# A change to a kernel

A Trainium2 kernel in raw Bass. Each change is traced through the code before it is run; then its result is given, and at the end why.

## The inputs

From the reference program:

~~~python
kernel_name = 'mk_seq_preln_d2_jaxref_r8_6b8b0d'
~~~

The reference program's inputs, by name, type and shape:

~~~text
L0_attn_x: float32 [4, 512, 128]
L0_attn_Wd_q_w: float32 [128, 64]
L0_attn_Wd_q_b: float32 [64]
L0_attn_Wu_q_w: float32 [64, 128]
L0_attn_Wu_q_b: float32 [128]
L0_attn_Wq_r_w: float32 [64, 128]
L0_attn_Wq_r_b: float32 [128]
L0_attn_Wk_r_w: float32 [128, 128]
L0_attn_Wk_r_b: float32 [128]
L0_attn_Wd_kv_w: float32 [128, 64]
L0_attn_Wd_kv_b: float32 [64]
L0_attn_Wu_k_w: float32 [64, 128]
L0_attn_Wu_k_b: float32 [128]
L0_attn_Wu_v_w: float32 [64, 128]
L0_attn_Wu_v_b: float32 [128]
L0_attn_Wo_w: float32 [128, 128]
L0_attn_Wo_b: float32 [128]
L0_ffn_Wqkv: float32 [6, 128, 3072]
L0_ffn_q_scale: float32 [6, 64]
L0_ffn_k_scale: float32 [6, 64]
L0_ffn_Wo: float32 [6, 1024, 128]
L0_ffn_ln_g: float32 [6, 128]
L0_ffn_ln_b: float32 [6, 128]
L0_ffn_W1: float32 [6, 128, 682]
L0_ffn_b1: float32 [6, 682]
L0_ffn_W2: float32 [6, 341, 128]
L0_ffn_b2: float32 [6, 128]
L1_attn_wq: float32 [128, 128]
L1_attn_bq: float32 [128]
L1_attn_wk: float32 [128, 128]
L1_attn_bk: float32 [128]
L1_attn_wv: float32 [128, 128]
L1_attn_bv: float32 [128]
L1_attn_wo: float32 [128, 128]
L1_attn_bo: float32 [128]
L1_ffn_gate_w: float32 [16, 128]
L1_ffn_w1: float32 [16, 128, 512]
L1_ffn_w2: float32 [16, 512, 128]
~~~

## The kernel

This version passes the check below. Parts that the changes do not touch are left out, as marked.

~~~python
from contextlib import ExitStack
import concourse.bass as bass
from concourse import mybir
import numpy as np
F32 = mybir.dt.float32
BF16 = mybir.dt.bfloat16
U32 = mybir.dt.uint32
I32 = mybir.dt.int32
ALU = mybir.AluOpType
ACT = mybir.ActivationFunctionType
AX = mybir.AxisListType
P = 128
BATCH, SEQ = 4, 512
TILES = SEQ // P
TOKENS = BATCH * SEQ
NT = TOKENS // P
EPS = 1e-5
AH, AD = 16, 8
# ... lines 19 to 24 stand in the diff
INNER = LH * LD
# ... lines 26 to 31 stand in the diff
SLOTS = NE * CAP
class Chain:
    def __init__(self, eng, sem, start):
        self.eng, self.sem, self.value = eng, sem, start
    def link(self, ins):
        ins.then_inc(self.sem, 1)
        self.value = self.value + 1
        self.eng.wait_ge(self.sem, self.value)
def build(nc, I, out):
    with ExitStack() as ctx:
        def sb(name, shape, dt=F32):
            return ctx.enter_context(nc.sbuf_tensor(name, shape, dt))
        def sem(name):
            return ctx.enter_context(nc.semaphore(name))
        bank = ctx.enter_context(nc.psum_tensor("bank", [P, 8, 512], F32))
        xT = sb("xT", [P, BATCH, SEQ])
        zT = sb("zT", [P, BATCH, SEQ])
# ... lines 49 to 59 stand in the diff
        maskr = sb("maskr", [P, 512], BF16)
        moe_c = sb("moe_c", [P, 3, NE])
        wdq = sb("wdq", [P, 64])
        wdkv = sb("wdkv", [P, 64])
        wuq = sb("wuq", [64, P])
# ... lines 65 to 72 left out
        bias = sb("bias", [P, 16])
        wqkv = sb("wqkv", [P, 3 * INNER])
        wol = sb("wol", [P, PAIRS, P])
        w1 = sb("w1", [P, 2 * FF])
        w2 = sb("w2", [P, 3, P])
        lb = sb("lb", [P, 10])
        qks = sb("qks", [P, 2, LD])
        rotCl = sb("rotCl", [P, TILES, 2 * LD])
# ... lines 81 to 88 stand in the diff
        xf = sb("xf", [P, SEQ])
        kD = sb("kD", [P, 2, PAIRS, 2, WIN + P])
        qT = sb("qT", [P, 2, PAIRS, P])
        vbuf = sb("vbuf", [P, 4096])
        vD = vbuf[:, :].rearrange("p (w c r d) -> p w c r d", w=4, c=PAIRS, r=2)
# ... lines 94 to 123 stand in the diff
        yo = big[0:HC, 0, 0:512].rearrange("p (a c d) -> p a c d", a=2, c=2)
        gat = qT[:, :, :, :].rearrange("p a b d -> p (a b) d")
        fin = big[:, 3, :].rearrange("p (a d) -> p a d", d=P)
        disp = nc.dram_tensor("dispatch_rows", (SLOTS + TOKENS, P), F32, kind="Internal").ap()
        yrow = nc.dram_tensor("expert_rows", (SLOTS, P), F32, kind="Internal").ap()
        ld_x, ld_c, ld_w = sem("ld_x"), sem("ld_c"), sem("ld_w")
        init, zeros_set, settled, masks_set = sem("init"), sem("zeros_set"), sem("settled"), sem("masks_set")
        x_tr, x_in = sem("x_tr"), sem("x_in")
        ln_mean, ln_c, ln_sq, ln_var, ln_r, ln_i, ln_out = (
# ... lines 133 to 142 stand in the diff
        l_xs, l_qk, l_v, l_sq, l_vc, l_qn, l_rb = (
            sem(n) for n in ("l_xs", "l_qk", "l_v", "l_sq", "l_vc", "l_qn", "l_rb"))
        l_ra, l_yq, l_yk, l_tr, l_trc, l_s, l_e, l_p = (
            sem(n) for n in ("l_ra", "l_yq", "l_yk", "l_tr", "l_trc", "l_s", "l_e", "l_p"))
        l_pt, l_ptc, l_pv, l_on, l_ot, l_oc, l_wo, l_res, l_xf, l_fn = (
            sem(n) for n in ("l_pt", "l_ptc", "l_pv", "l_on", "l_ot", "l_oc", "l_wo", "l_res", "l_xf", "l_fn"))
        f_h, f_g, f_hd, f_y = sem("f_h"), sem("f_g"), sem("f_hd"), sem("f_y")
        m_lg, m_sh, m_ex, m_oh, m_cum, m_ch, m_idx = (
            sem(n) for n in ("m_lg", "m_sh", "m_ex", "m_oh", "m_cum", "m_ch", "m_idx"))
        m_tk, m_tkc, m_zero, m_sc, m_xd = (sem(n) for n in ("m_tk", "m_tkc", "m_zero", "m_sc", "m_xd"))
        m_w, m_yo = [[sem(f"{n}{j}") for j in range(2)] for n in ("m_w", "m_yo")]
        m_d, m_dc, m_h, m_hc, m_y, m_yc, m_g = (
            sem(n) for n in ("m_d", "m_dc", "m_h", "m_hc", "m_y", "m_yc", "m_g"))
        m_xo, m_fin, m_out = sem("m_xo"), sem("m_fin"), sem("m_out")
# ... lines 157 to 167 left out
        def ln_centre(dve, k, src, b0):
            dve.wait_ge(ln_mean, k + 1)
            dve.tensor_tensor(xc[:, :], src, bank[:, b0, :], ALU.subtract).then_inc(ln_c, 1)
        def ln_scale(dve, k, dst):
            dve.wait_ge(ln_r, k + 1)
            dve.reciprocal(sqn[:, :], rstd[:, :]).then_inc(ln_i, 1)
            dve.wait_ge(ln_i, k + 1)
            dve.tensor_tensor(dst, xc[:, :], sqn[:, :], ALU.mult).then_inc(ln_out, 1)
        def ln_vector(dve, k, src, dst, b0, b1):
            ln_centre(dve, k, src, b0)
            ln_scale(dve, k, dst)
        def ln_scalar(act, k, b1):
            act.wait_ge(ln_c, k + 1)
            act.activation(sqn[:, :], xc[:, :], ACT.Square).then_inc(ln_sq, 1)
            act.wait_ge(ln_var, k + 1)
# ... lines 183 to 189 stand in the diff
        def col(name):
            return I[name].rearrange("(p o) -> p o", o=1)
        gw = sb("gw", [P, NE])
        weight_loads = [
            (wdq[:, :], I["L0_attn_Wd_q_w"]), (wdkv[:, :], I["L0_attn_Wd_kv_w"]),
            (wuq[:, :], I["L0_attn_Wu_q_w"]), (wuk[:, :], I["L0_attn_Wu_k_w"]), (wuv[:, :], I["L0_attn_Wu_v_w"]),
            (wqr[:, 0, :], I["L0_attn_Wq_r_w"]), (wqr[:, 1, :], I["wqr_swapped"]),
            (wkr[:, 0, :], I["L0_attn_Wk_r_w"]), (wkr[:, 1, :], I["wkr_swapped"]),
            (wo[:, 0, :], I["L0_attn_Wo_w"]), (wo[:, 1, :], I["wo_t"]),
            (wq1[:, 0, :], I["wq_t"]), (wq1[:, 1, :], I["wq_swapped"]),
            (wk1[:, 0, :], I["wk_t"]), (wk1[:, 1, :], I["wk_swapped"]), (wv1[:, :], I["wv_t"]),
            (bias[0:64, 0:1], col("L0_attn_Wd_q_b")), (bias[0:64, 1:2], col("L0_attn_Wd_kv_b")),
# ... lines 202 to 212 left out
        SEED, LAYER0, ATT1, MOE0 = BATCH, 2 * BATCH, (2 + DEPTH) * BATCH, (3 + DEPTH) * BATCH
        LDQ, LDF = 3 * 16, 13 * 16
        @block.sync
        def _(sp):
            sp.dma_start(ident[:, :], I["c_ident"]).then_inc(ld_x, 16)
            sp.dma_start(big[:, 0, :].rearrange("p (a d) -> p a d", d=P), xrows).then_inc(ld_x, 16)
            for dst, src in const_loads + weight_loads:
                sp.dma_start(dst, src).then_inc(ld_c, 16)
            sp.wait_ge(zeros_set, 1)
            for j in range(5):
                sp.dma_start(disp[j * 512:(j + 1) * 512, :].rearrange("(p r) d -> p (r d)", r=4),
                             oTl[:, 0, :]).then_inc(m_zero, 16)
            def load_layer(l, first):
                if not first:
                    sp.wait_ge(l_v, l * (4 * TILES * BATCH))
                    settle(sp)
                    sp.wait_ge(l_qk, l * (TILES * BATCH))
                    settle(sp)
                sp.dma_start(wqkv[:, :], I["L0_ffn_Wqkv"][l, :, :]).then_inc(ld_qkv, 16)
                if not first:
                    sp.wait_ge(l_tab, l * 3)
                    settle(sp)
                for j, name in enumerate(("L0_ffn_q_scale", "L0_ffn_k_scale")):
                    sp.dma_start(qks[:, j, :], I[name][l, :].rearrange("(o d) -> o d", o=1).broadcast_to([P, LD])).then_inc(ld_qkv, 16)
                if not first:
                    sp.wait_ge(l_wo, l * BATCH)
                sp.dma_start(wol[:, :, :], I["L0_ffn_Wo"][l, :, :].rearrange("(a p) d -> p a d", p=P)).then_inc(ld_f, 16)
                if not first:
                    sp.wait_ge(step_done, l * BATCH + LAYER0 + 1)
                sp.dma_start(w1[:, :], I["L0_ffn_W1"][l, :, :]).then_inc(ld_f, 16)
                sp.dma_start(w2[:, 0:2, :], I["L0_ffn_W2"][l, 0:256, :].rearrange("(a p) d -> p a d", p=P)).then_inc(ld_f, 16)
                sp.dma_start(w2[0:FCH[2][1], 2, :], I["L0_ffn_W2"][l, 256:FF, :]).then_inc(ld_f, 16)
                for j, name in enumerate(("L0_ffn_ln_g", "L0_ffn_ln_b", "L0_ffn_b2")):
                    sp.dma_start(lb[:, j:j + 1], I[name][l, :].rearrange("(p o) -> p o", o=1)).then_inc(ld_f, 16)
                for j in range(6):
                    c0, n = FCH[j % 3]
                    c0 += FF * (j // 3)
                    sp.dma_start(lb[0:n, 3 + j:4 + j], I["L0_ffn_b1"][l, c0:c0 + n].rearrange("(p o) -> p o", o=1)).then_inc(ld_f, 16)
# ... lines 251 to 256 stand in the diff
                    sp.wait_ge(m_y, e - 1)
                sp.dma_start(ew1[:, e % 2, :], I["L1_ffn_w1"][e]).then_inc(m_w[e % 2], 16)
                sp.dma_start(ew2[:, e % 2, :, :], I["L1_ffn_w2"][e].rearrange("(f p) d -> p f d", p=P)).then_inc(m_w[e % 2], 16)
            sp.wait_ge(m_fin, 4)
            sp.dma_start(out.rearrange("a (c p) d -> p (a c) d", p=P), fin).then_inc(m_out, 16)
# ... lines 262 to 276 stand in the diff
            pool.wait_ge(step_done, LAYER0 + 1)
            pool.memset(vbuf[:, :], 0.0).then_inc(zeros_set, 1)
            pool.sem_inc(l_trs, 1)
            with pool.Fori(0, DEPTH) as l:
                pool.wait_ge(l_tab, l * 3 + 3)
                settle(pool)
                with pool.Fori(0, BATCH) as b:
                    for i in range(TILES):
# ... lines 285 to 291 left out
                        pool.tensor_tensor(r4[:, :, :, 0:h], q4[:, :, :, h:], tab[:, :, :, 0:h], ALU.mult).then_inc(l_rb, 1)
                        pool.tensor_tensor(r4[:, :, :, h:], q4[:, :, :, 0:h], tab[:, :, :, h:], ALU.mult).then_inc(l_rb, 1)
                        pool.wait_ge(l_ra, T + 1)
                        pool.wait_ge(l_rb, 2 * T + 2)
                        pool.tensor_tensor(rotB[:, INNER:], rotA[:, INNER:], rotB[:, INNER:], ALU.add).then_inc(l_yk, 1)
                        if i + 1 < TILES:
                            pool.wait_ge(l_trc, 3 * T + 3)
# ... lines 299 to 304 stand in the diff
            pool.wait_ge(m_tkc, 4)
            for i in range(NT):
                pool.indirect_dma_start(disp, bass.IndirectOffsetOnAxis(ap=idx[:, 0, i:i + 1], axis=0),
                                        xtok[:, i, :], None).then_inc(m_sc, 16)
# ... lines 309 to 320 left out
        def _(pe):
# ... lines 322 to 329 left out
            def attention(a):
                base = ATT1 if a else 0
                with pe.Fori(0, BATCH) as b:
                    k, n = base + b, a * BATCH + b
                    pe.wait_ge(step_done, k + 1)
                    ln_tensor(pe, k, xT[:, b, :], 0, 1)
                    pe.wait_ge(ln_out, k + 1)
                    if a == 0:
                        pe.matmul(bank[0:64, 2, :], wdq[:, :], xn[:, :], start=True, stop=True).then_inc(a_lat, 1)
                        pe.matmul(bank[0:64, 3, :], wdkv[:, :], xn[:, :], start=True, stop=True).then_inc(a_lat, 1)
# ... lines 340 to 346 left out
                        pe.matmul(bank[:, 3, :], wkr[:, 1, :], xn[:, :], start=True, stop=True).then_inc(a_k, 1)
# ... lines 348 to 351 left out
                    else:
                        pe.matmul(bank[:, 5, :], wq1[:, 0, :], xn[:, :], start=True, stop=True)
                        pe.matmul(bank[:, 6, :], wq1[:, 1, :], xn[:, :], start=True, stop=True).then_inc(a_q, 1)
                        pe.matmul(bank[:, 2, :], wk1[:, 0, :], xn[:, :], start=True, stop=True)
                        pe.matmul(bank[:, 3, :], wk1[:, 1, :], xn[:, :], start=True, stop=True).then_inc(a_k, 1)
                        for c in range(TILES):
# ... lines 358 to 389 stand in the diff
                    for u in range(UNITS):
                        if u + 1 < UNITS:
                            scores_t(2 * u + 2)
                            scores_t(2 * u + 3)
                        j, kt = divmod(u, TILES)
                        pe.wait_ge(a_p, n * PAIRQ + 2 * u + 2)
# ... lines 396 to 402 stand in the diff
                    pe.wait_ge(a_oc, HG * (n + 1))
                    for qt in range(TILES):
                        for j in range(HG):
                            t = pe.transpose(bank[:, qt, j * P:(j + 1) * P], oU[:, j, qt * P:(qt + 1) * P], ident[:, :])
                        t.then_inc(a_ob, 1)
                    for qt in range(TILES):
                        pe.wait_ge(a_on, n * TILES + qt + 1)
                        pe.transpose(bank[:, 4, qt * P:(qt + 1) * P], on[:, qt % 2, :], ident[:, :]).then_inc(a_ot, 1)
# ... lines 411 to 413 left out
            with pe.Fori(0, BATCH) as b:
                k = SEED + b
                pe.wait_ge(step_done, k + 1)
                ln_tensor(pe, k, xT[:, b, :], 0, 1)
            def tiles(l, b, tail):
# ... lines 419 to 463 left out
                def scores(i):
# ... lines 465 to 467 left out
                    for a in range(2):
                        pe.matmul(bank[:, 4 + a, :], maskw[:, min(i, 1), :], maskr[:, :], start=True, stop=False,
                                  skip_group_check=True)
# ... lines 471 to 474 left out
                    for c in range(PAIRS):
                        for w in range(4):
                            m = pe.matmul(bank[32 * w:32 * w + 32, 4 + c // 4, (c % 4) * P:(c % 4 + 1) * P],
                                          qT[:, i % 2, c, w * WIN:(w + 1) * WIN],
                                          kD[:, i % 2, c, :, w * WIN:(w + 2) * WIN], start=False, stop=True,
                                          tile_position=(0, 32 * w), skip_group_check=True)
# ... lines 481 to 510 left out
                if tail:
                    pe.wait_ge(step_done, LAYER0 + it)
# ... lines 513 to 544 left out
            def ffn_in(it):
                pe.wait_ge(l_fn, it + 1)
                for j in range(2):
                    c0, n = FCH[j]
                    pe.matmul(bank[0:n, 2 * j, :], w1[:, FF + c0:FF + c0 + n], xn[:, :], start=True, stop=True).then_inc(f_h, 1)
                    pe.matmul(bank[0:n, 2 * j + 1, :], w1[:, c0:c0 + n], xn[:, :], start=True, stop=True).then_inc(f_h, 1)
            def ffn_in_last(it):
                c0, n = FCH[2]
                pe.wait_ge(f_hd, 3 * it + 1)
                pe.matmul(bank[0:n, 0, :], w1[:, FF + c0:FF + c0 + n], xn[:, :], start=True, stop=True).then_inc(f_h, 1)
                pe.matmul(bank[0:n, 1, :], w1[:, c0:c0 + n], xn[:, :], start=True, stop=True).then_inc(f_h, 1)
# ... lines 556 to 561 left out
            with pe.Fori(0, DEPTH) as l:
                pe.wait_ge(ld_qkv, l * LDQ + LDQ)
                pe.wait_ge(zeros_set, 2)
                pe.wait_ge(step_done, l * BATCH + LAYER0 + 1)
# ... lines 566 to 580 left out
            with pe.Fori(0, BATCH) as b:
                k = MOE0 + b
                pe.wait_ge(step_done, k + 1)
                ln_tensor(pe, k, xT[:, b, :], 0, 1)
            pe.wait_ge(step_done, MOE0 + BATCH + 1)
            zf = zT[:, :, :].rearrange("p b t -> p (b t)")
            for i in range(NT):
                m = pe.matmul(bank[:, 2, i * NE:(i + 1) * NE], zf[:, i * P:(i + 1) * P], gw[:, :], start=True, stop=True)
            m.then_inc(m_lg, 1)
            for i in range(NT):
# ... lines 591 to 598 stand in the diff
            def bring(e):
                if e >= 2:
                    pe.wait_ge(m_dc, e - 1)
                for c in range(2):
                    t = pe.transpose(bank[:, e % 2, c * HC:(c + 1) * HC], xd[:, 2 * e + c, :], ident[0:HC, 0:HC])
# ... lines 604 to 631 left out
        def _(act):
            def attention(a):
                base = ATT1 if a else 0
                with act.Fori(0, BATCH) as b:
                    k, n = base + b, a * BATCH + b
                    act.wait_ge(step_done, k + 1)
                    ln_scalar(act, k, 1)
                    if a == 0:
                        act.wait_ge(a_lat, 2 * n + 1)
                        act.activation(cq, bank[0:64, 2, :], ACT.Identity, bias=bias[0:64, 0:1]).then_inc(a_latc, 1)
                        act.wait_ge(a_lat, 2 * n + 2)
                        act.activation(ckv, bank[0:64, 3, :], ACT.Identity, bias=bias[0:64, 1:2]).then_inc(a_latc, 1)
                    act.wait_ge(a_v, n + 1)
# ... lines 645 to 650 stand in the diff
                        if u >= 2:
                            act.wait_ge(a_pv, n * UNITS + u - 1)
                        q = 2 * (i % 3)
                        act.activation(pT[:, u % 2, 2 * half:2 * half + 2, :], bank[:, q:q + 2, :], ACT.Exp).then_inc(a_p, 1)
                    act.wait_ge(a_ot, (n + 1) * TILES)
                    act.activation(oT, bank[:, 4, :], ACT.Identity,
                                   bias=bias[:, 8 + 6 * a:9 + 6 * a]).then_inc(a_otc, 1)
            for b in range(BATCH):
# ... lines 659 to 667 stand in the diff
            def tiles(l, b, tail):
                it = l * BATCH + b
                if tail:
                    act.wait_ge(l_v, 4 * TILES * it)
                    settle(act)
                act.activation(xs[0:64, WIN:], zT[0:64, b, :], ACT.Copy).then_inc(l_xs, 1)
# ... lines 674 to 677 left out
                def values(i):
                    T = it * TILES + i
                    for w in range(4):
                        act.wait_ge(l_v, 4 * T + w + 1)
                        for r in range(2):
                            act.activation(vD[64 * r:64 * r + 64, w, :, r, :],
                                           bank[64 * r:64 * r + 64, 6 + w % 2, :].rearrange("p (c d) -> p c d", d=LD),
                                           ACT.Copy).then_inc(l_vc, 1)
# ... lines 686 to 691 left out
                for i in range(TILES):
                    T = it * TILES + i
                    act.wait_ge(l_tr, 2 * T + 1)
                    act.activation(qT[:, i % 2, :, :], bank[:, 4:6, :].rearrange("p a (c t) -> p (a c) t", t=P), ACT.Copy).then_inc(l_trc, 1)
                    act.wait_ge(l_tr, 2 * T + 2)
                    settle(act)
                    for r in range(2):
                        act.activation(kD[64 * r:64 * r + 64, i % 2, :, r, WIN:],
                                       bank[64 * r:64 * r + 64, 6:8, :].rearrange("p a (c t) -> p (a c) t", t=P), ACT.Copy).then_inc(l_trc, 1)
# ... lines 701 to 706 left out
                    act.activation(sc[:, 1, :], sc[:, 0, :], ACT.Exp, scale=8.0).then_inc(l_p, 1)
                    act.wait_ge(l_pt, T + 1)
                    act.activation(sc[:, 3, :], bank[:, 6:8, :].rearrange("p a t -> p (a t)"), ACT.Copy).then_inc(l_ptc, 1)
# ... lines 710 to 716 left out
                    act.activation(oTl[:, :, i * P:(i + 1) * P],
                                   bank[:, 6:8, :].rearrange("p a (c t) -> p (a c) t", t=P), ACT.Copy).then_inc(l_oc, 1)
            def shift_half(it, b):
                act.wait_ge(l_res, it + 1)
                settle(act)
                act.activation(xf[0:64, :], zT[0:64, b, :], ACT.Copy).then_inc(l_xf, 1)
            def gate(it, j):
                n = FCH[j][1]
                act.wait_ge(f_h, 6 * it + 2 * j + 1)
                act.activation(gates[0:n, j, :], bank[0:n, 2 * (j % 2), :], ACT.Gelu, bias=lb[0:n, 6 + j:7 + j]).then_inc(f_g, 1)
            with act.Fori(0, DEPTH) as l:
                act.wait_ge(zeros_set, 2)
                act.wait_ge(step_done, l * BATCH + LAYER0 + 1)
# ... lines 730 to 741 left out
            with act.Fori(0, BATCH) as b:
                act.wait_ge(step_done, MOE0 + b + 1)
                ln_scalar(act, MOE0 + b, 1)
            act.wait_ge(m_tk, 1)
            for q in range(4):
                act.activation(xtok[:, 4 * q:4 * q + 4, :], bank[:, 3 + q, :].rearrange("p (a d) -> p a d", d=P), ACT.Copy).then_inc(m_tkc, 1)
            act.wait_ge(m_sh, 1)
            act.activation(rt[:, 1, :], rt[:, 0, :], ACT.Exp).then_inc(m_ex, 1)
# ... lines 750 to 762 left out
        def _(dve):
            NEWTON = 2 + 3 * 3
            def inverse_root(ch, out, s):
                u = small[:, 5, :]
                ch.link(dve.tensor_scalar(s, s, 1e-24, None, ALU.max))
                ch.link(dve.tensor_scalar(out.bitcast(I32), s.bitcast(I32), -0.5, float(0x5F3759DF), ALU.mult, ALU.add))
                for _ in range(3):
                    ch.link(dve.scalar_tensor_tensor(out=u, in0=s, scalar=-0.5, in1=out, op0=ALU.mult, op1=ALU.mult))
                    ch.link(dve.tensor_tensor(u, u, out, ALU.mult))
                    ch.link(dve.scalar_tensor_tensor(out=out, in0=u, scalar=1.5, in1=out, op0=ALU.add, op1=ALU.mult))
            def attention(a):
                base = ATT1 if a else 0
                with dve.Fori(0, BATCH) as b:
# ... lines 776 to 819 stand in the diff
                    for qt in range(TILES):
                        dve.wait_ge(a_ob, n * TILES + qt + 1)
                        o4 = bank[:, qt, :].rearrange("p (j g e) -> p j g e", j=HG, g=4)
                        r3 = rinv[:, qt * AH:(qt + 1) * AH].rearrange("p (j g) -> p j g", j=HG)
                        dve.reciprocal(r3, o4[:, :, :, AD]).then_inc(a_rc, 1)
# ... lines 825 to 831 stand in the diff
                                             in1=xT[:, b, :], op0=ALU.add, op1=ALU.add).then_inc(step_done, 1)
            dve.wait_ge(ld_c, LOADED)
# ... lines 834 to 840 stand in the diff
            with dve.Fori(0, BATCH) as b:
                k = SEED + b
                dve.wait_ge(step_done, k + 1)
                ln_vector(dve, k, xT[:, b, :], zT[:, b, :], 0, 1)
                dve.wait_ge(ln_out, k + 1)
                dve.memset(tick[:, :], 0.0).then_inc(step_done, 1)
            ss, nrm = small[:, 0, :], small[:, 1, :]
            mx, den, rden = small[:, 2, 0:LH], small[:, 3, 0:LH], small[:, 4, 0:LH]
            def tiles(l, b, tail):
# ... lines 850 to 853 left out
                dve.tensor_copy(xs[64:P, WIN + 1:], zT[64:P, b, 0:SEQ - 1]).then_inc(l_xs, 1)
                def norm(i):
                    T = it * TILES + i
                    ch = Chain(dve, l_chr, T * (NEWTON + 1))
# ... lines 858 to 860 left out
                    dve.tensor_tensor(qn.rearrange("p (h d) -> p h d", d=LD),
                                      bank[:, 0:4, :].rearrange("p a (h d) -> p (a h) d", d=LD),
                                      nrm.unsqueeze(2).broadcast_to([P, 2 * LH, LD]), ALU.mult).then_inc(l_qn, 1)
                def rotate_1(i):
# ... lines 865 to 868 left out
                    dve.tensor_tensor(rotA.rearrange("p (a h d) -> p a h d", a=2, h=LH), qn.rearrange("p (a h d) -> p a h d", a=2, h=LH),
                                      rotCl[:, i, :].rearrange("p (a d) -> p a d", a=2).unsqueeze(2).broadcast_to([P, 2, LH, LD]),
                                      ALU.mult).then_inc(l_ra, 1)
                def rotate_2(i):
# ... lines 873 to 875 left out
                    dve.tensor_tensor(rotB[:, 0:INNER], rotA[:, 0:INNER], rotB[:, 0:INNER], ALU.add).then_inc(l_yq, 1)
                def softmax(i):
                    T = it * TILES + i
                    ch = Chain(dve, l_chs, T * 3)
# ... lines 880 to 882 left out
                    dve.tensor_tensor(sc[:, 0, :].rearrange("p (h j) -> p h j", j=64), s3,
                                      mx.unsqueeze(2).broadcast_to([P, LH, 64]), ALU.subtract).then_inc(l_e, 1)
                def sums(i):
                    T = it * TILES + i
                    ch = Chain(dve, l_chs, T * 3 + 1)
# ... lines 888 to 890 left out
                def normalise(i):
                    T = it * TILES + i
                    dve.wait_ge(l_pv, T + 1)
                    dve.tensor_tensor(sc[:, 2, :].rearrange("p (h d) -> p h d", d=LD),
                                      bank[:, 4:6, :].rearrange("p a (h d) -> p (a h) d", d=LD),
                                      rden.unsqueeze(2).broadcast_to([P, LH, LD]), ALU.mult).then_inc(l_on, 1)
# ... lines 897 to 923 left out
            def residual(it, b):
                dve.wait_ge(l_wo, it + 1)
                dve.tensor_tensor(zT[:, b, :], bank[:, 4, :], zT[:, b, :], ALU.add).then_inc(l_res, 1)
                dve.wait_ge(l_res, it + 1)
                settle(dve)
                dve.tensor_copy(xf[64:P, 1:], zT[64:P, b, 0:SEQ - 1]).then_inc(l_xf, 1)
# ... lines 930 to 946 left out
            with dve.Fori(0, DEPTH) as l:
# ... lines 948 to 953 left out
                for lo in range(2):
                    o, s = (slice(0, h), slice(h, LD)) if lo == 0 else (slice(h, LD), slice(0, h))
                    dve.tensor_tensor(rotSl[:, :, :].rearrange("p c (a d) -> p c a d", a=2)[:, :, :, o],
                                      rotS[:, :, :].rearrange("p c (a d) -> p c a d", a=2)[:, :, :, o],
                                      qk2[:, :, s].unsqueeze(1).broadcast_to([P, TILES, 2, h]), ALU.mult).then_inc(l_tab, 1)
# ... lines 959 to 972 left out
            with dve.Fori(0, BATCH) as b:
                dve.wait_ge(step_done, ATT1 + 1)
                dve.tensor_tensor(xT[:, b, :], xT[:, b, :], zT[:, b, :], ALU.add).then_inc(x_sum, 1)
            dve.wait_ge(x_sum, BATCH)
            attention(1)
            with dve.Fori(0, BATCH) as b:
                k = MOE0 + b
                dve.wait_ge(step_done, k + 1)
                ln_vector(dve, k, xT[:, b, :], zT[:, b, :], 0, 1)
                dve.wait_ge(ln_out, k + 1)
                dve.memset(tick[:, :], 0.0).then_inc(step_done, 1)
# ... lines 984 to 990 left out
            ch = Chain(dve, m_ch, 0)
# ... lines 992 to 994 left out
            dve.tensor_tensor(g3(0), lg, bc(mxl), ALU.subtract).then_inc(m_sh, 1)
# ... lines 996 to 1003 left out
            dve.wait_ge(m_cum, 1)
# ... lines 1005 to 1037 left out
def constants():
    f = np.float32
    c = {"c_ident": np.eye(P, dtype=f), "c_mean": np.full((P, P), 1.0 / P, f)}
    c["c_upper"] = np.triu(np.ones((P, P), f))
    pos = np.arange(SEQ, dtype=f)
    ids = np.arange(P // 2, dtype=f)
    theta0 = (f(10000.0) ** (f(-2.0) * ids) / f(P // 2)).astype(f)
    ang0 = (pos[:, None] * theta0[None, :]).astype(f)
    theta1 = (f(10000.0) ** (f(-2.0) * np.arange(AD // 2, dtype=f) / f(AD))).astype(f)
    ang1 = (pos[:, None] * theta1[None, :]).astype(f)
    j = np.arange(P)
    a0, a1 = ang0[:, j // 2].T.astype(np.float64), ang1[:, (j % AD) // 2].T.astype(np.float64)
    s0 = np.where(j % 2 == 0, -1.0, 1.0)[:, None]
# ... lines 1051 to 1060 stand in the diff
    base = ((half + f(0.4 * LD)) / f(1.4 * LD)).astype(f)
    power = ((pos - SEQ // 2) / f(WIN // 2)).astype(f)
    scale = (base[None, :].astype(np.float64) ** power[:, None].astype(np.float64)).astype(f).astype(np.float64)
    tabs = []
    for t, sign in ((np.cos(fr), (1, 1)), (np.sin(fr), (-1, 1))):
# ... lines 1066 to 1068 left out
        tabs.append(np.concatenate(full, 1).reshape(TILES, P, 2 * LD).transpose(1, 0, 2).astype(f))
    c["c_rotC"], c["c_rotS"] = tabs
    w = np.zeros((P, 2, P), f)
# ... lines 1072 to 1112 left out
~~~

## The check

Each version is built for the chip and then run in the instruction-level simulator with its race detector on. The run must end, and the outputs must be finite and agree with the reference within bounds. A version can fail by a data race, a semaphore race, a deadlock, NaN or inf, wrong values, a read of memory that it has not written, or a refusal by the build. The simulator fills memory that was never written with NaN and refuses most reads of bytes that still belong to an earlier tile.

## Change 1, to the kernel above

~~~diff
--- before.py
+++ after.py
@@ -19,6 +19,9 @@
 HG = 4
 UNITS = TILES * HG
 PAIRQ = 2 * UNITS
+STACK = [(0, 0), (0, 1), (1, 0), (1, 1), (0, 2), (2, 0)]
+STACK_ROW = [0, 8, 16, 24, 40, 48]
+MAX_ROW = 32
 AV = 32
 DEPTH, LH, LD, WIN = 6, 16, 64, 32
 PAIRS = LH // 2
@@ -26,6 +29,7 @@
 FF = int(P * 4 * 2 / 3)
 FCH = [(0, 128), (128, 128), (256, FF - 256)]
 NEG = -1e30
+SCALE = [float(np.sqrt(np.float32(AH + 64 + 64))), float(np.sqrt(np.float32(AD)))]
 NE, DFF = 16, 512
 CAP = 160
 HC = CAP // 2
@@ -49,11 +53,11 @@
         ident = sb("ident", [P, P])
         mean_w = sb("mean_w", [P, P])
         upper = sb("upper", [P, P])
-        ones = sb("ones", [P, P])
         ropeC = sb("ropeC", [P, 2, SEQ])
         ropeS = sb("ropeS", [P, 2, SEQ])
-        headsel = sb("headsel", [P, 2, HG])
-        maxrow = sb("maxrow", [P, 2, HG])
+        onesrow = sb("onesrow", [P, 1])
+        packed_q, packed_k, packed_m = sb("packed_q", [P, 3, 512]), sb("packed_k", [P, 3, 512]), sb("packed_m", [P, 256])
+        sel_q, sel_k, sel_m = (packed_q[:, :, :].bitcast(BF16), packed_k[:, :, :].bitcast(BF16), packed_m[:, :].bitcast(BF16))
         rotC = sb("rotC", [P, TILES, 2 * LD])
         rotS = sb("rotS", [P, TILES, 2 * LD])
         maskw = sb("maskw", [P, 2, P], BF16)
@@ -81,8 +85,7 @@
         rotSl = sb("rotSl", [P, TILES, 2 * LD])
         xc = sb("xc", [P, SEQ])
         sqn = sb("sqn", [P, SEQ])
-        rstd = sb("rstd", [P, SEQ])
-        xn = sb("xn", [P, SEQ])
+        xn = xc
         tick = sb("tick", [P, 1])
         eps = sb("eps", [P, 1])
         xs = sb("xs", [P, WIN + SEQ])
@@ -94,30 +97,37 @@
         v2 = vbuf[:, :].rearrange("p (b w t) -> p b w t", b=2, w=4)
         big = sb("big", [P, 4, 2048])
         rotA, qn, sq, rotB = (big[:, j, :] for j in range(4))
-        mask_f = big[:, 2, 0:768]
         sc = sb("sc", [P, 4, 1024])
+        mask_f = sc[:, 0, 0:768]
         oTl = sb("oTl", [P, PAIRS, SEQ])
         small = sb("small", [P, 8, 32])
         gates = sb("gates", [P, 3, SEQ])
+        rstd = gates[:, 2, :]
         hT = sb("hT", [P, 3, SEQ])
         cq, ckv = hT[0:64, 0, :], hT[0:64, 1, :]
         tA, tB = gates[:, 0, :], gates[:, 1, :]
         qf, kf = gates[:, 2, :], hT[:, 2, :]
-        qm = big[:, 0, :].rearrange("p (j t) -> p j t", j=HG)
-        nm = big[:, 1, :].rearrange("p (q j c) -> p q j c", q=TILES, j=HG)
+        parts = big[:, 0, :].bitcast(BF16).rearrange("p (a t) -> p a t", t=SEQ)
+        nmp = big[:, 1, 0:512].rearrange("p (q c) -> p q c", c=P)
+        nm, nmr = (big[:, 1, c:c + 64].rearrange("p (q h) -> p q h", h=AH) for c in (512, 576))
+        nmb = big[:, 1, 640:672].bitcast(BF16).rearrange("p (q h) -> p q h", h=AH)
+        nmT = big[:, 1, 768:1024].bitcast(BF16)
+        tC = big[:, 1, 1024:1536]
         pT = big[:, 2:4, :].rearrange("p b (g t) -> p b g t", g=HG)
-        km = v2[:, 0, :, :]
+        qst = oTl[:, :, :].bitcast(BF16).rearrange("p a (r t) -> p a r t", r=2)
+        kst = vbuf[:, 0:2048].bitcast(BF16).rearrange("p (a t) -> p a t", t=SEQ)
         va = v2[:, 1, :, :].rearrange("p c (h e) -> p c h e", h=AH)
         oU = sc[:, 0:2, :].rearrange("p a (b t) -> p (a b) t", b=2)
         rinv = small[:, 0:2, :].rearrange("p a b -> p (a b)")
         on = sc[:, 3, 0:256].rearrange("p (b t) -> p b t", b=2)
         oT = sc[:, 3, 512:1024]
+        ones = rotCl[:, 0, :]
         xtok = sc[:, 0:2, :].rearrange("p a (b d) -> p (a b) d", d=P)
         idx = sb("idx", [P, 2, NT], U32)
         rt = big[:, 1:3, :].rearrange("p a (b t) -> p (a b) t", t=256)
         rs = small
-        ew1 = sb("ew1", [P, 2, DFF])
-        ew2 = sb("ew2", [P, 2, 4, P])
+        ew1 = wqkv[:, 0:1024].rearrange("p (b f) -> p b f", b=2)
+        ew2 = wqkv[:, 1024:2048].rearrange("p (b f d) -> p b f d", b=2, f=4)
         xd = oTl[0:HC, :, :].rearrange("p a (b d) -> p (a b) d", d=P)
         dT = v2[:, 0, 0:2, 0:CAP]
         eh = v2[:, 1, :, 0:2 * CAP].rearrange("p (a b) (c t) -> p a b c t", a=2, c=2)
@@ -133,10 +143,12 @@
             sem(n) for n in ("ln_mean", "ln_c", "ln_sq", "ln_var", "ln_r", "ln_i", "ln_out"))
         step_done = sem("step_done")
         a_lat, a_latc, a_q, a_k, a_v, a_vc = (sem(n) for n in ("a_lat", "a_latc", "a_q", "a_k", "a_v", "a_vc"))
-        a_qf, a_kf, a_ch, a_rc = sem("a_qf"), sem("a_kf"), sem("a_ch"), sem("a_rc")
+        a_qf, a_kf, a_ch, a_ch1, a_rc = sem("a_qf"), sem("a_kf"), sem("a_ch"), sem("a_ch1"), sem("a_rc")
+        a_sk, a_sq, a_ke, a_qe, a_qo, a_nm, a_tc, a_sm, a_me, a_mo = (
+            sem(n) for n in ("a_sk", "a_sq", "a_ke", "a_qe", "a_qo", "a_nm", "a_tc", "a_sm", "a_me", "a_mo"))
         x_sum = sem("x_sum")
-        a_clr, a_s, a_mx, a_t, a_q2, a_st, a_p, a_pv, a_oc, a_ob = (
-            sem(n) for n in ("a_clr", "a_s", "a_mx", "a_t", "a_q2", "a_st", "a_p", "a_pv", "a_oc", "a_ob"))
+        a_clr, a_s, a_mx, a_t, a_st, a_p, a_pv, a_oc, a_ob = (
+            sem(n) for n in ("a_clr", "a_s", "a_mx", "a_t", "a_st", "a_p", "a_pv", "a_oc", "a_ob"))
         a_on, a_ot, a_otc, a_wo = sem("a_on"), sem("a_ot"), sem("a_otc"), sem("a_wo")
         ld_qkv, ld_f = sem("ld_qkv"), sem("ld_f")
         l_chr, l_chs, l_tab, l_kh, l_trs = sem("l_chr"), sem("l_chs"), sem("l_tab"), sem("l_kh"), sem("l_trs")
@@ -183,7 +195,8 @@
             act.activation(rstd[:, :], bank[:, b1, :], ACT.Sqrt, bias=eps[:, 0:1]).then_inc(ln_r, 1)
         const_loads = [
             (mean_w[:, :], I["c_mean"]), (ropeC[:, :, :], I["c_ropeC"]), (ropeS[:, :, :], I["c_ropeS"]),
-            (headsel[:, :, :], I["c_headsel"]), (maxrow[:, :, :], I["c_maxrow"]), (rotC[:, :, :], I["c_rotC"]), (rotS[:, :, :], I["c_rotS"]),
+            (onesrow[:, :], I["c_onesrow"]),
+            (packed_q[:, :, :], I["c_selq"]), (packed_k[:, :, :], I["c_selk"]), (packed_m[:, :], I["c_selm"]), (rotC[:, :, :], I["c_rotC"]), (rotS[:, :, :], I["c_rotS"]),
             (mask_f[:, 0:256], I["c_maskw"]), (mask_f[:, 256:768], I["c_maskr"]), (moe_c[:, :, :], I["c_moe"]),
             (upper[:, :], I["c_upper"]),
         ]
@@ -251,6 +264,7 @@
             load_layer(0, True)
             with sp.Fori(1, DEPTH) as l:
                 load_layer(l, False)
+            sp.wait_ge(step_done, ATT1 + 1)
             for e in range(NE):
                 if e >= 2:
                     sp.wait_ge(m_h, e - 1)
@@ -262,15 +276,14 @@
             sp.wait_ge(m_out, 16)
         @block.gpsimd
         def _(pool):
-            pool.memset(oTl[:, 0, :], 0.0).then_inc(zeros_set, 1)
+            pool.memset(oTl[:, :, :], 0.0).then_inc(zeros_set, 1)
             pool.memset(xs[:, 0:WIN + 1], 0.0).then_inc(init, 1)
             pool.memset(xf[:, 0:1], 0.0).then_inc(init, 1)
             pool.memset(kD[:, 0, :, :, :], 0.0).then_inc(init, 1)
             pool.memset(kD[:, 1, :, :, :], 0.0).then_inc(init, 1)
-            pool.memset(ones[:, :], 1.0).then_inc(init, 1)
             pool.memset(eps[:, :], EPS).then_inc(init, 1)
             def clear():
-                pool.memset(big[:, 1, :], 0.0).then_inc(a_clr, 1)
+                pool.memset(nmp, 0.0).then_inc(a_clr, 1)
                 pool.memset(va[:, :, :, AD + 1:], 0.0).then_inc(a_clr, 1)
                 pool.memset(va[:, :, :, AD:AD + 1], 1.0).then_inc(a_clr, 1)
             clear()
@@ -299,6 +312,8 @@
                             settle(pool)
                             pool.tensor_copy(kD[:, (i + 1) % 2, :, :, 0:WIN], kD[:, i % 2, :, :, P:P + WIN]).then_inc(l_kh, 1)
             pool.wait_ge(step_done, ATT1 + 1)
+            pool.memset(oTl[:, :, :], 0.0).then_inc(zeros_set, 1)
+            pool.memset(ones, 1.0).then_inc(zeros_set, 1)
             clear()
             pool.wait_ge(m_zero, 5 * 16)
             pool.wait_ge(m_idx, 2)
@@ -358,32 +373,57 @@
                             m = pe.matmul(bank[:, 0, c * P:(c + 1) * P], xn[:, c * P:(c + 1) * P], wv1[:, :],
                                           start=True, stop=True)
                         m.then_inc(a_v, 1)
-                    pe.wait_ge(a_qf, 4 * (n + 1))
-                    pe.wait_ge(a_kf, 5 * (n + 1))
+                    pe.wait_ge(a_qf, 3 * (n + 1))
+                    pe.wait_ge(a_kf, 3 * (n + 1))
                     pe.wait_ge(a_vc, n + 1)
+                    for half in range(2):
+                        for p in range(4 * half, 4 * half + 4):
+                            for part in range(3):
+                                m = pe.matmul(bank[:, p, :], sel_k[:, part, p * P:(p + 1) * P], parts[:, 3 + part, :],
+                                              start=(part == 0), stop=(part == 2))
+                        m.then_inc(a_sk, 1)
+                    for half in range(2):
+                        pe.wait_ge(a_ke, 2 * n + half + 1)
+                        for p in range(4 * half, 4 * half + 4):
+                            for part in range(3):
+                                for r in range(2):
+                                    m = pe.matmul(bank[64 * r:64 * r + 64, p, :], sel_q[:, part, p * P + 64 * r:p * P + 64 * r + 64],
+                                                  parts[:, part, :], start=(part == 0), stop=(part == 2), skip_group_check=True)
+                        m.then_inc(a_sq, 1)
                     for u in range(UNITS):
                         qt, j = divmod(u, HG)
-                        if u >= 2:
+                        if u < 2:
+                            pe.wait_ge(a_qe, 2 * n + u + 1)
+                            pe.wait_ge(a_qo, 2 * n + u + 1)
+                        else:
                             pe.wait_ge(a_mx, n * UNITS + u - 1)
                         for g in range(4):
-                            m = pe.matmul(bank[:, 4 * (u % 2) + g, :], qm[32 * g:32 * g + 32, j, qt * P:(qt + 1) * P],
-                                          kf[32 * g:32 * g + 32, :], start=True, stop=True, tile_position=(32 * g, 0))
+                            h = 4 * j + g
+                            m = pe.matmul(bank[:, 4 * (u % 2) + g, :], qst[:, h // 2, h % 2, qt * P:(qt + 1) * P],
+                                          kst[:, h // 2, :], start=True, stop=True)
                         m.then_inc(a_s, 1)
-                    pe.wait_ge(a_mx, (n + 1) * UNITS)
+                    pe.wait_ge(a_nm, n + 1)
                     for qt in range(TILES):
-                        for j in range(HG):
-                            t = pe.transpose(bank[:, qt, j * P:(j + 1) * P], nm[:, qt, j, :], ident[:, :])
-                        t.then_inc(a_t, 1)
-                    pe.wait_ge(a_q2, TILES * (n + 1))
+                        t = pe.transpose(bank[:, 0, qt * P:(qt + 1) * P], nmp[:, qt, :], ident[:, :])
+                    t.then_inc(a_t, 1)
+                    pe.wait_ge(a_tc, n + 1)
+                    for half in range(2):
+                        for p in range(4 * half, 4 * half + 4):
+                            for r in range(2):
+                                h = 2 * p + r
+                                m = pe.matmul(bank[64 * r + MAX_ROW:64 * r + MAX_ROW + 32, p, :], sel_m[:, 32 * h:32 * h + 32], nmT,
+                                              start=True, stop=True, tile_position=(0, 64 * r + MAX_ROW), skip_group_check=True)
+                        m.then_inc(a_sm, 1)
+                    pe.wait_ge(a_me, 2 * (n + 1))
+                    pe.wait_ge(a_mo, 2 * (n + 1))
                     def scores_t(i):
                         u, half = divmod(i, 2)
                         j, kt = divmod(u, TILES)
                         if i >= 3:
                             pe.wait_ge(a_p, n * PAIRQ + i - 2)
                         for r in range(2):
-                            g = 2 * half + r
-                            m = pe.matmul(bank[:, 2 * (i % 3) + r, :], km[32 * g:32 * g + 32, j, kt * P:(kt + 1) * P],
-                                          qm[32 * g:32 * g + 32, j, :], start=True, stop=True, tile_position=(32 * g, 0))
+                            m = pe.matmul(bank[:, 2 * (i % 3) + r, :], kst[:, 2 * j + half, kt * P:(kt + 1) * P],
+                                          qst[:, 2 * j + half, r, :], start=True, stop=True)
                         m.then_inc(a_st, 1)
                     scores_t(0)
                     scores_t(1)
@@ -396,7 +436,7 @@
                         if kt == 0 and j >= 2:
                             pe.wait_ge(a_oc, n * HG + j - 1)
                         for g in range(4):
-                            m = pe.matmul(bank[32 * g:32 * g + AV, 6 + j % 2, :], va[:, kt, HG * g + j, :],
+                            m = pe.matmul(bank[32 * g:32 * g + AV, 6 + j % 2, :], va[:, kt, HG * j + g, :],
                                           pT[:, u % 2, g, :], start=(kt == 0), stop=(kt == TILES - 1),
                                           tile_position=(0, 32 * g))
                         m.then_inc(a_pv, 1)
@@ -591,8 +631,9 @@
                 t = pe.transpose(bank[:, 3 + i // 4, (i % 4) * P:(i % 4 + 1) * P], zf[:, i * P:(i + 1) * P], ident[:, :])
             t.then_inc(m_tk, 1)
             pe.wait_ge(m_oh, 1)
+            pe.wait_ge(zeros_set, 4)
             pe.matmul(bank[:, 7, 0:256], upper[:, :], rt[:, 3, :], start=True, stop=True)
-            pe.matmul(bank[:, 0, 0:256], ones[:, :], rt[:, 3, :], start=True, stop=True).then_inc(m_cum, 1)
+            pe.matmul(bank[:, 0, 0:256], ones, rt[:, 3, :], start=True, stop=True).then_inc(m_cum, 1)
             pe.wait_ge(m_idx, 2)
             pe.wait_ge(m_tkc, 4)
             pe.wait_ge(m_xd, 16)
@@ -645,6 +686,22 @@
                     act.wait_ge(a_clr, 3 * a + 3)
                     act.activation(va[:, :, :, 0:AD], bank[:, 0, :].rearrange("p (c h d) -> p c h d", c=TILES, h=AH),
                                    ACT.Copy).then_inc(a_vc, 1)
+                    for half in range(2):
+                        act.wait_ge(a_sk, 2 * n + half + 1)
+                        act.activation(kst[:, 4 * half:4 * half + 4, :], bank[:, 4 * half:4 * half + 4, :], ACT.Identity,
+                                       bias=onesrow[:, 0:1]).then_inc(a_ke, 1)
+                    act.wait_ge(m_zero, 5 * 16)
+                    act.wait_ge(zeros_set, 2 * a + 1)
+                    for half in range(2):
+                        act.wait_ge(a_sq, 2 * n + half + 1)
+                        act.activation(qst[0:64, 4 * half:4 * half + 4, 0, :], bank[0:64, 4 * half:4 * half + 4, :],
+                                       ACT.Copy).then_inc(a_qe, 1)
+                    act.wait_ge(a_t, n + 1)
+                    act.activation(nmT, bank[:, 0, :], ACT.Copy).then_inc(a_tc, 1)
+                    for half in range(2):
+                        act.wait_ge(a_sm, 2 * n + half + 1)
+                        act.activation(qst[MAX_ROW:MAX_ROW + 3, 4 * half:4 * half + 4, 0, :],
+                                       bank[MAX_ROW:MAX_ROW + 3, 4 * half:4 * half + 4, :], ACT.Copy).then_inc(a_me, 1)
                     for i in range(PAIRQ):
                         act.wait_ge(a_st, n * PAIRQ + i + 1)
                         u, half = divmod(i, 2)
@@ -659,9 +716,8 @@
                 act.wait_ge(x_tr, b + 1)
                 act.activation(xT[:, b, :], bank[:, b, :], ACT.Copy).then_inc(x_in, 1)
             act.wait_ge(ld_c, LOADED)
-            act.wait_ge(init, 6)
+            act.wait_ge(init, 5)
             attention(0)
-            act.wait_ge(m_zero, 5 * 16)
             with act.Fori(0, BATCH) as b:
                 act.wait_ge(step_done, SEED + b + 1)
                 ln_scalar(act, SEED + b, 1)
@@ -776,44 +832,54 @@
                     k, n = base + b, a * BATCH + b
                     dve.wait_ge(step_done, k + 1)
                     ln_vector(dve, k, xT[:, b, :], xn[:, :], 0, 1)
-                    ch = Chain(dve, a_ch, n * 7)
+                    ch = Chain(dve, (a_ch, a_ch1)[a], b * (16 - 2 * a))
                     for which in range(2):
                         dve.wait_ge((a_q, a_k)[which], n + 1)
                         plain, swap, up = ((5, 6, 4), (2, 3, 7))[which]
                         c = (4 + 6 * a) + 2 * which
+                        dst = (qf, kf)[which]
                         ch.link(dve.scalar_tensor_tensor(out=tA, in0=bank[:, plain, :], scalar=bias[:, c:c + 1],
                                                          in1=ropeC[:, a, :], op0=ALU.add, op1=ALU.mult))
                         ch.link(dve.scalar_tensor_tensor(out=tB, in0=bank[:, swap, :], scalar=bias[:, c + 1:c + 2],
                                                          in1=ropeS[:, a, :], op0=ALU.add, op1=ALU.mult))
-                        dst = (qf, kf)[which]
                         if a == 0:
                             ch.link(dve.tensor_tensor(tA, tA, tB, ALU.add))
-                            fin_op = dve.scalar_tensor_tensor(out=dst, in0=bank[:, up, :], scalar=bias[:, 2 + which:3 + which],
-                                                              in1=tA, op0=ALU.add, op1=ALU.add)
+                            ch.link(dve.scalar_tensor_tensor(out=dst, in0=bank[:, up, :], scalar=bias[:, 2 + which:3 + which],
+                                                             in1=tA, op0=ALU.add, op1=ALU.add))
                         else:
-                            ch.link(dve.tensor_tensor(rstd[:, :], tA, tB, ALU.add))
-                            fin_op = dve.tensor_copy(dst, rstd[:, :])
+                            ch.link(dve.tensor_tensor(dst, tA, tB, ALU.add))
                         if which == 0:
-                            ch.link(fin_op)
-                            for j in range(HG):
-                                dve.tensor_scalar(qm[:, j, :], qf, headsel[:, a, j:j + 1], None, ALU.mult).then_inc(a_qf, 1)
-                        else:
-                            fin_op.then_inc(a_kf, 1)
-                            dve.wait_ge(a_kf, 5 * n + 1)
-                            for j in range(HG):
-                                dve.tensor_scalar(km[:, j, :], kf, maxrow[:, 0, j:j + 1], maxrow[:, 1, j:j + 1],
-                                                  ALU.mult, ALU.add).then_inc(a_kf, 1)
+                            ch.link(dve.tensor_scalar(dst, dst, 1.0 / SCALE[a], None, ALU.mult))
+                        high, middle, low = (parts[:, 3 * which + p, :] for p in range(3))
+                        done = (a_qf, a_kf)[which]
+                        dve.tensor_copy(high, dst).then_inc(done, 1)
+                        dve.wait_ge(done, 3 * n + 1)
+                        ch.link(dve.tensor_tensor(tC, dst, high, ALU.subtract))
+                        dve.tensor_copy(middle, tC).then_inc(done, 1)
+                        dve.wait_ge(done, 3 * n + 2)
+                        dve.tensor_tensor(low, tC, middle, ALU.subtract).then_inc(done, 1)
+                    dve.wait_ge(m_zero, 5 * 16)
+                    dve.wait_ge(zeros_set, 2 * a + 1)
+                    for half in range(2):
+                        dve.wait_ge(a_sq, 2 * n + half + 1)
+                        dve.tensor_copy(qst[64:P, 4 * half:4 * half + 4, 1, :], bank[64:P, 4 * half:4 * half + 4, :]).then_inc(a_qo, 1)
                     dve.wait_ge(a_clr, 3 * a + 3)
                     for u in range(UNITS):
                         qt, j = divmod(u, HG)
-                        r = AD * ((j + 1) % HG)
                         dve.wait_ge(a_s, n * UNITS + u + 1)
-                        dve.tensor_reduce(nm[:, qt, j, r:P:32], bank[:, 4 * (u % 2):4 * (u % 2) + 4, :], AX.X, ALU.max,
+                        dve.tensor_reduce(nm[:, qt, HG * j:HG * j + HG], bank[:, 4 * (u % 2):4 * (u % 2) + 4, :], AX.X, ALU.max,
                                           negate=True).then_inc(a_mx, 1)
-                    for qt in range(TILES):
-                        dve.wait_ge(a_t, n * TILES + qt + 1)
-                        part = qm[:, :, qt * P:(qt + 1) * P]
-                        dve.tensor_tensor(part, part, bank[:, qt, :].rearrange("p (j t) -> p j t", j=HG), ALU.add).then_inc(a_q2, 1)
+                    dve.wait_ge(a_mx, (n + 1) * UNITS)
+                    ch.link(dve.tensor_copy(nmb, nm))
+                    ch.link(dve.tensor_copy(nmp[:, :, 0:AH], nmb))
+                    ch.link(dve.tensor_tensor(nmr, nm, nmb, ALU.subtract))
+                    ch.link(dve.tensor_copy(nmb, nmr))
+                    ch.link(dve.tensor_copy(nmp[:, :, 32:32 + AH], nmb))
+                    dve.tensor_tensor(nmp[:, :, 64:64 + AH], nmr, nmb, ALU.subtract).then_inc(a_nm, 1)
+                    for half in range(2):
+                        dve.wait_ge(a_sm, 2 * n + half + 1)
+                        dve.tensor_copy(qst[64 + MAX_ROW:64 + MAX_ROW + 3, 4 * half:4 * half + 4, 1, :],
+                                        bank[64 + MAX_ROW:64 + MAX_ROW + 3, 4 * half:4 * half + 4, :]).then_inc(a_mo, 1)
                     for j in range(HG):
                         dve.wait_ge(a_pv, n * UNITS + (j + 1) * TILES)
                         dve.tensor_copy(oU[:, j, :], bank[:, 6 + j % 2, :]).then_inc(a_oc, 1)
@@ -825,7 +891,7 @@
                         dve.wait_ge(a_rc, n * TILES + qt + 1)
                         if qt >= 2:
                             dve.wait_ge(a_ot, n * TILES + qt - 1)
-                        dve.tensor_tensor(on[:, qt % 2, :].rearrange("p (g j d) -> p j g d", g=4, d=AD), o4[:, :, :, 0:AD],
+                        dve.tensor_tensor(on[:, qt % 2, :].rearrange("p (j g d) -> p j g d", g=4, d=AD), o4[:, :, :, 0:AD],
                                           r3.unsqueeze(3).broadcast_to([P, HG, 4, AD]), ALU.mult).then_inc(a_on, 1)
                     dve.wait_ge(a_wo, n + 1)
                     dve.scalar_tensor_tensor(out=xT[:, b, :], in0=bank[:, 5, :], scalar=bias[:, 9 + 6 * a:10 + 6 * a],
@@ -834,7 +900,7 @@
             dve.wait_ge(x_in, BATCH)
             dve.tensor_copy(maskw[:, :, :].rearrange("p a t -> p (a t)"), mask_f[:, 0:256]).then_inc(masks_set, 1)
             dve.tensor_copy(maskr[:, :], mask_f[:, 256:768]).then_inc(masks_set, 1)
-            dve.wait_ge(init, 6)
+            dve.wait_ge(init, 5)
             dve.wait_ge(masks_set, 2)
             dve.memset(tick[:, :], 0.0).then_inc(step_done, 1)
             attention(0)
@@ -1051,10 +1117,21 @@
     s1 = np.where(j % AD < AD // 2, -1.0, 1.0)[:, None]
     c["c_ropeC"] = np.stack([np.cos(a0), np.cos(a1)], 1).astype(f)
     c["c_ropeS"] = np.stack([np.sin(a0) * s0, np.sin(a1) * s1], 1).astype(f)
-    sel = ((j // AD) % 4)[:, None] == np.arange(4)[None, :]
-    c["c_headsel"] = np.stack([sel / np.sqrt(f(AH + 64 + 64)), sel / np.sqrt(f(AD))], 1).astype(f)
-    row = (j % 32)[:, None] == (AD * ((np.arange(HG) + 1) % HG))[None, :]
-    c["c_maxrow"] = np.stack([1.0 - row, 1.0 * row], 1).astype(f)
+    one = np.uint16(0x3F80)
+    selq, selk = (np.zeros((P, 3, AH, 64), np.uint16) for _ in range(2))
+    selm = np.zeros((P, AH, 32), np.uint16)
+    c["c_onesrow"] = np.zeros((P, 1), f)
+    for h in range(AH):
+        for (pq, pk), row in zip(STACK, STACK_ROW):
+            for d in range(AD):
+                selq[AD * h + d, pq, h, row + d] = one
+                selk[AD * h + d, pk, h, row + d] = one
+        for part in range(3):
+            selm[32 * part + h, h, part] = one
+    for r in range(2):
+        c["c_onesrow"][64 * r + MAX_ROW:64 * r + MAX_ROW + 3] = 1.0
+    c["c_selq"], c["c_selk"] = (v.reshape(P, 3, 1024).view(f) for v in (selq, selk))
+    c["c_selm"] = selm.reshape(P, 512).view(f)
     half = np.arange(0, LD, 2, dtype=f)
     inv_freq = (f(1.0) / f(10000.0) ** (half / f(LD))).astype(f)
     fr = (pos[:, None] * inv_freq[None, :]).astype(f).astype(np.float64)
~~~

### Trace

1. Hunks in order.
- STACK, STACK_ROW, MAX_ROW and SCALE are added.
- `ones`, `headsel` and `maxrow` give way to `onesrow`, `packed_q/k/m` and bf16 views of them.
- `xn = xc`. `rstd` becomes `gates[:, 2, :]`. `mask_f` moves to `sc`.
- `parts`, `nmp`, `nm`, `nmr`, `nmb`, `nmT` and `tC` lie in `big`. `qst` lies in `oTl`, `kst` in `vbuf`, `ones` in `rotCl`, `ew1`/`ew2` in `wqkv`.
- Semaphores: `a_q2` goes; `a_ch1` and ten more come.
- const_loads changes. sp gets a wait on ATT1+1.
- Pool memsets all of `oTl`, again after layers, plus `ones`. init drops to 5.
- PE builds stacked K and Q, scores at K=128, transposes maxima into bank 0, and adds max rows.
- ACT and DVE get the matching evacuations. Head order changes in `va` and `on`. constants() builds the selectors.

2. Space. Removed per partition: 512+32+32+2048+2048+4096+4096 = 12864 B. Added: 4+6144+6144+1024 = 13316 B. Growth is 452 B; the total cannot be formed, because lines 65 to 72 are left out.

3. View sizes. `parts`: 2048 fp32 are 4096 bf16, 8 rows, 6 used. `nm` 512:576, `nmr` 576:640, `nmb` 640:672 (64 bf16), `nmT` 768:1024 (512 bf16) and `tC` 1024:1536 are disjoint. `qst` is 8x2x512 bf16 over 8x512 fp32. `kst` is `vbuf[:, 0:2048]`, and `va` starts at 2048. `ew1` and `ew2` end at column 2048 of 3072. The selectors have 3x16x64 uint16, viewed as (P,3,512) fp32, which matches.

4. Chain values. For a=0, which=0 links tA, tB, add, up, scale, tC: 6. which=1 links 5. The maxima link 5 more, total 16. For a=1: 5+4+5 = 14. `b * (16 - 2 * a)` gives both, and a=1 has its own `a_ch1` from 0. These agree. `done` gets three increments per trip: waits 3n+1, 3n+2, and 3(n+1) on PE.

5. Does `xn = xc` break a reader? `dve.tensor_tensor(dst, xc[:, :], sqn[:, :], ALU.mult)` works in place at equal addresses after `ln_r`, which ACT raises after its Square of `xc`. The next `ln_centre` waits `ln_mean` from PE, and PE matmuls complete in program order according to the Trainium skill's TensorE page, so earlier readers of `xn` are finished. The layer's own normalisation lines are left out.

6. Does `rstd` collide with `qf`? DVE's reciprocal reads `rstd` before it writes `qf`. ACT's next Sqrt needs `ln_var`, which follows the next `ln_c`, far behind the last read of `qf`. In the layers `gates[0:n, 2, :]` is written after that layer's `f_h`, hence after `ln_out`. DVE's gate product precedes its next `ln_c` if the unseen order is the natural one.

7. K build, n=0. PE waits a_qf 3, a_kf 3, a_vc 1, so banks 0 and 2 to 7 are evacuated. Half 0 fills banks 0-3, half 1 fills 4-7. ACT waits a_sk 1, writes `kst[:, 0:4]`, raises a_ke to 1; PE's Q half 0 waits 1, half 1 waits 2. No bank is rewritten before its read. At n=7 the values are 15 and 16, consistent.

8. Q build. Outputs for r=0 cover quadrants 0-1 and for r=1 quadrants 2-3. `start=True` clears bits per bank and written quadrant, so the interleaved groups do not disturb each other. ACT reads `bank[0:64]` while DVE reads `bank[64:P]` of the same banks: is this a collision? The skill's PSUM page lets different quadrants of one bank be accessed together. The output at partition 64 has no `tile_position`; the column follows from the start partition, so nothing printed refuses it.

9. Who fills the other half of `qst`? Pool's `pool.memset(oTl[:, :, :], 0.0)` gives zeros_set 1, and `m_zero` 80 protects the five DMAs reading `oTl[:, 0, :]`. ACT and DVE wait both. For a=1 zeros_set has been 2 (vbuf), then 3 after the new memset; the wait is 3. Only Pool increments it, in program order on a FIFO queue. `ones` brings 4, and PE waits 4. `zeros_set` 2 in the layers still means the vbuf memset, since value 3 needs ATT1+1.

10. Scores. u=0 waits a_qe 1 and a_qo 1, reads pairs 0-1 (half 0), writes banks 0-3. u=1 waits 2 and writes banks 4-7. u=2 waits a_mx 1, heads 8-11, already built. u=15 waits a_mx 14. DVE writes `nm[:, qt, 4j:4j+4]`, which is head 4j+g.

11. Maxima. DVE waits a_mx 16, then each bf16 step is linked. `nmp` has columns 0-15, 32-47, 64-79; `clear()` zeroed the others, behind `a_clr` 3a+3. Four transposes fill bank 0's 512 columns; ACT makes `nmT` before PE's a_tc wait lets it rewrite bank 0. `selm[32 * part + h, h, part]` picks the three parts into partitions 32-34 or 96-98. ACT reads quadrant 1, DVE quadrant 3. Both operands there start on a quadrant.

12. Do the arithmetic rows meet? STACK_ROW blocks cover 0-31 and 40-55; rows 32-34 are free. `kst` holds 0+1 there from `onesrow`. During the first scores `qst` has zeros in 32-34, so the maximum is unaffected. Six products keep terms to roughly fp32 size; scale matches the old headsel factor.

13. Second scores. PE waits a_me 2 and a_mo 2. Pair 2j+half with r is head 4j+2half+r, stored in pT row 2half+r; PV uses `va[:, kt, HG * j + g, :]`, and `on` is now (j g d). Head order is consistent to Wo. Banks 6-7 are free when PV begins, after a_mo.

14. Reused weights. sp waits ATT1+1 = 33 before loading into `wqkv`; step_done reaches 33 only after 24 layer steps, all qkv reads done. `mask_f` in `sc` is read by DVE before the first step_done; `oU` comes later.

15. Removed init increment: ACT and DVE wait 5, and five memsets remain. Any wait on PE, and LOADED's definition, are in left-out lines. The two extra const loads need LOADED to follow the list.

16. Forecast: no fault follows from the printed lines. The riskiest new access is PE reading all 128 partitions of `qst` over `oTl` in attention(1), closed by the waits `zeros_set, 2 * a + 1` ahead of the a_qe and a_qo increments. Residual risk is in unseen lines (LOADED, the layer's ordering of gates) and space. A pass is expected.

Verdict before the run: it passes the check (chance of passing: 80 in 100).

### Result

The version passed the check.

## Why change 1 passed

A near version failed with a data race:

~~~text
RaceCondition: Single-core race (core 0)
WRITE(big) without proper synchronization with prior op WRITE(big) which is Pool instruction #11, but this WRITE is only synchronized with Pool instructions through #10.
Prior Instruction I-285 :  PL Memset out=[dt.float32@big_set+2048:[[8192, 128], [1, 2048]]] mode=Const constant=0  update:S[a_clr]++1
Current Instruction I-4481 : DVE TensorTensor wait:S[a_qf]>=R[DVE_tmp_4478] out=[dt.float32@big_set+3072:[[8192, 128], [1, 512]]] in=[dt.float32@gates_set+1024:[[1536, 128], [1, 512]], dt.bfloat16@big_set:[[16384, 128], [1, 512]]] op=AluOpType.subtract  update:S[a_ch]++1
~~~

From that version to this one:

~~~diff
--- before.py
+++ after.py
@@ -284,5 +284,5 @@
             pool.memset(eps[:, :], EPS).then_inc(init, 1)
             def clear():
-                pool.memset(big[:, 1, :], 0.0).then_inc(a_clr, 1)
+                pool.memset(nmp, 0.0).then_inc(a_clr, 1)
                 pool.memset(va[:, :, :, AD + 1:], 0.0).then_inc(a_clr, 1)
                 pool.memset(va[:, :, :, AD:AD + 1], 1.0).then_inc(a_clr, 1)
~~~

The easiest break was between Pool's `clear()` and the new scratch in `big[:, 1, :]`. DVE writes `tC`, columns 1024 to 1535, through `ch.link(dve.tensor_tensor(tC, dst, high, ALU.subtract))`. Its `dve.wait_ge(a_clr, 3 * a + 3)` comes only later, before the maxima. Nothing printed before the `tC` write makes DVE wait for the first `a_clr` increment.

`pool.memset(nmp, 0.0)` keeps this safe. `nmp` is columns 0 to 511, so the memset shares no byte with `tC`. The writes of `nm` and `nmp` stand behind the `a_clr` wait.

The near version cleared the whole row. Its message names Pool memset I-285 at `big_set+2048`, 2048 elements (2048 to 4095), against DVE I-4481 at `big_set+3072`, 512 elements (3072 to 3583), synchronised with Pool only through #10 while the memset is #11. The narrowed memset ends at element 2559.

The deciding rule is in the message: two writes to the same bytes by different engines need a synchronisation covering the earlier one. The overlap and the late wait come from the code. For the near version on a chip (not run), a late memset could zero part of `tC` before `middle` and `low` are formed from it.

The trace in hindsight. The forecast was right, but no step tested the deciding pair. Step 3 calls `nm`, `nmr`, `nmb`, `nmT` and `tC` disjoint and leaves `nmp` out. Step 11 puts `clear()` "behind `a_clr` 3a+3", which holds for `nmp` but not for `tC`, written before that wait. 

Recounted and right: growth of 452 B, chains of 16 and 14, `step_done` at 33, five init memsets.

The pass settles, for the checker, the doubts on space, `LOADED` and any init wait on PE, which rested on left-out lines, and step 6's "if the unseen order is the natural one". Step 16's choice, `qst` over `oTl`, is a real risk and its `zeros_set` waits do close it.

To carry over. When new scratch is placed in a buffer that another engine clears, compare the clear's exact element range with each new view, and find the first write of each view relative to the wait on that clear, not only the view that needs the zeros.
